# A change to a kernel

A Trainium2 kernel in raw Bass. Each change is traced through the code before it is run; then its result is given, and at the end why.

## The inputs

From the reference program:

~~~python
kernel_name = 'mk_flamingo_gated_d1_seqx_r2_308a24'
~~~

The reference program's inputs, by name, type and shape:

~~~text
x: float32 [4, 1024, 512]
ctx_768: float32 [4, 2048, 384]
g_xattn: float32 [1]
g_ffn: float32 [1]
L0_xattn_Wq: float32 [512, 512]
L0_xattn_bq: float32 [512]
L0_xattn_Wk: float32 [384, 512]
L0_xattn_bk: float32 [512]
L0_xattn_Wv: float32 [384, 512]
L0_xattn_bv: float32 [512]
L0_xattn_Wo: float32 [512, 512]
L0_xattn_bo: float32 [512]
L0_ffn_ln_gamma: float32 [512]
L0_ffn_ln_beta: float32 [512]
L0_ffn_fc1_q: int32 [512, 2048]
L0_ffn_fc1_scales: float32 [4, 2048]
L0_ffn_fc1_bias: float32 [2048]
L0_ffn_fc2_q: int32 [2048, 512]
L0_ffn_fc2_scales: float32 [16, 512]
L0_ffn_fc2_bias: float32 [512]
~~~

## The kernel

This version passes the check below. Parts that the changes do not touch are left out, as marked.

~~~python
from contextlib import ExitStack
import concourse.bass as bass
from concourse import mybir
ALU = mybir.AluOpType
ACT = mybir.ActivationFunctionType
AX_X = mybir.AxisListType.X
F32 = mybir.dt.float32
F32R = mybir.dt.float32r
I32 = mybir.dt.int32
P = 128
BANK = 512
HEADS = 16
D = 32
# ... lines 14 to 16 left out
def need(eng, sem, value):
    if isinstance(value, int) and value <= 0:
        return
    eng.wait_ge(sem, value)
# ... lines 21 to 23 left out
def at(base, slot, lag, unroll, total):
    item = unroll * base + (slot - lag)
    if isinstance(item, int) and not 0 <= item < total:
        return None
    return item
def run_steps(eng, step, total, unroll, first=1, last=0, tail=0):
    bodies = total // unroll
    for base in range(first):
        for slot in range(unroll):
            step(base, slot)
    with eng.Fori(first, bodies - last) as base:
        for slot in range(unroll):
            step(base, slot)
    for s in range((bodies - last) * unroll, total + tail):
        step(s // unroll, s % unroll)
# ... lines 39 to 41 left out
        self.ps = ctx.enter_context(nc.psum_tensor("ps", [P, 8, BANK], F32))
    def sb(self, ctx, name, shape, dt=F32):
        return ctx.enter_context(self.nc.sbuf_tensor(name, shape, dt))
    def sem(self, ctx, name):
        return ctx.enter_context(self.nc.semaphore(name))
# ... lines 47 to 54 left out
def project_queries(k, A, x, wq, bq, qT_d):
    nc, ps = k.nc, k.ps
    B, SQ, C = x.shape
    KT = C // P
    CH = B * SQ // BANK
    PER = SQ // BANK
    TT = BANK // P
    SCALE = float(D) ** -0.5
    x_rows = x.rearrange("b (t p) c -> (b t) p c", p=P)
    with ExitStack() as ctx:
        sb = lambda name, shape, dt=F32: k.sb(ctx, "pq_" + name, shape, dt)
        sem = lambda name: k.sem(ctx, "pq_" + name)
# ... lines 67 to 72 left out
        x_in = [sb(f"x_in{i}", [P, TT, C]) for i in range(2)]
# ... lines 74 to 91 left out
        norm_done = sem("norm_done")
# ... lines 93 to 191 left out
        def _(dve):
            def step(base, slot):
# ... lines 194 to 200 left out
                if (s := at(base, slot, 0, 2, CH)) is not None:
# ... lines 202 to 212 left out
                    for t in range(TT):
                        dve.tensor_scalar(x_in[slot][:, t, :], x_in[slot][:, t, :], meanvar[:, t, 0:1],
                                          rstd[:, t:t + 1], ALU.subtract, ALU.mult).then_inc(norm_done, 1)
                if (c := at(base, slot, 2, 2, CH)) is not None:
                    need(dve, q_stored[slot], 32 * base - 32)
                    for m in range(KT):
                        dve.wait_ge(qhi_done, KT * c + m + 1)
                        hi = q_hi[slot][:, m, :].bitcast(F32)
                        dve.scalar_tensor_tensor(q_lo[slot][:, m, :], ps[:, 4 + m, :], bias[:, m:m + 1], hi,
                                                 ALU.add, ALU.subtract).then_inc(qlo_done, 1)
                        need(dve, finite_done, KT * c + m)
                        dve.scalar_tensor_tensor(A["not_finite"][:, :], hi, 0.0, A["not_finite"][:, :], ALU.mult,
                                                 ALU.add).then_inc(finite_done, 1)
            dve.wait_ge(w_in, 32)
            dve.wait_ge(const, 6)
            dve.tensor_scalar(w[:, :, :], w[:, :, :], SCALE, None, ALU.mult).then_inc(setup, 1)
            dve.tensor_scalar(bias[:, :], bias_raw[:, :], SCALE, None, ALU.mult).then_inc(setup, 1)
# ... lines 230 to 234 left out
def project_keys_values(k, A, ctx_in, wk, bk, wv, bv, kT_d, v_d):
    nc, ps = k.nc, k.ps
    B, SK, CK = ctx_in.shape
    C = wk.shape[1]
    KT, MT = CK // P, C // P
    CH = B * SK // BANK
    PER = SK // BANK
    TT = BANK // P
    OUT = MT + TT
    rows = ctx_in.rearrange("b (t p) c -> (b t) p c", p=P)
    with ExitStack() as ctx:
        sb = lambda name, shape, dt=F32: k.sb(ctx, "kv_" + name, shape, dt)
        sem = lambda name: k.sem(ctx, "kv_" + name)
# ... lines 248 to 276 left out
        stored = [sem(f"stored{i}") for i in range(2)]
# ... lines 278 to 288 left out
        def _(sp):
            def step(base, slot):
# ... lines 291 to 295 left out
                if (c := at(base, slot, 1, PER, CH)) is not None:
# ... lines 297 to 300 left out
                    for part, kk in ((0, k_hi), (1, k_lo)):
                        dst = kT_d[part][bass.ds(C * batch, C), BANK * chunk:BANK * (chunk + 1)]
                        sp.dma_start(dst.rearrange("(m p) n -> p m n", p=P), kk[par][:, :, :].bitcast(F32)) \
                            .then_inc(stored[par], 16)
                    need(sp, v_done, TT * (c + 1))
                    dst = v_d[bass.ds(HEADS * batch, HEADS), :, TT * D * chunk:TT * D * (chunk + 1)]
                    sp.dma_start(dst.rearrange("h p n -> p h n"), v_out[par][:, :, :]).then_inc(stored[par], 16)
# ... lines 308 to 311 left out
            sp.dma_start(v_bias[:, :], bv.partition_broadcast(P)).then_inc(w_in, 16)
            run_steps(sp, step, CH, PER, first=1, tail=1)
            for i in range(2):
                sp.wait_ge(stored[i], 48 * (CH // 2))
# ... lines 316 to 355 left out
        def _(act):
            def step(base, slot):
                if (s := at(base, slot, 0, 2, CH)) is not None:
                    need(act, kv_done, OUT * (s - 1))
                    for kt in range(KT):
                        need(act, c_turned, KT * s + kt + 1)
                        act.activation(cT_hi[slot][:, kt, :], ps[:, kt, :], ACT.Identity).then_inc(chi_done, 1)
# ... lines 363 to 373 left out
        def _(dve):
            def step(base, slot):
# ... lines 376 to 381 left out
                if (c := at(base, slot, 1, 2, CH)) is not None:
                    par = (slot - 1) % 2
                    need(dve, stored[par], 48 * (base + (slot - 1) // 2))
                    for m in range(MT):
                        dve.wait_ge(khi_done, MT * c + m + 1)
                        hi = k_hi[par][:, m, :].bitcast(F32)
                        dve.scalar_tensor_tensor(k_lo[par][:, m, :], ps[:, 4 + m, :], k_bias[:, m:m + 1], hi,
                                                 ALU.add, ALU.subtract).then_inc(klo_done, 1)
                        need(dve, finite_done, MT * c + m)
                        dve.scalar_tensor_tensor(A["not_finite"][:, :], hi, 0.0, A["not_finite"][:, :], ALU.mult,
                                                 ALU.add).then_inc(finite_done, 1)
# ... lines 393 to 410 left out
            dve.tensor_reduce(ends[:, 3:4], A["not_finite"][:, :], AX_X, ALU.add).then_inc(path, 1)
# ... lines 412 to 418 left out
            dve.tensor_tensor(pick[:, 0:1], found[:, 0:1], found[:, 1:2], ALU.mult).then_inc(path, 1)
            dve.wait_ge(path, 7)
            dve.tensor_scalar(pick[:, 1:2], pick[:, 0:1], (0.99 * CLAMP / D) ** 2, None, ALU.is_gt).then_inc(path, 1)
            dve.tensor_scalar(pick[:, 2:3], found[:, 2:3], -CLAMP, CLAMP, ALU.mult, ALU.add).then_inc(path, 1)
            dve.wait_ge(path, 9)
            dve.tensor_tensor(A["clip_path"][:, :], pick[:, 1:2], found[:, 2:3], ALU.max).then_inc(path, 1)
            dve.wait_ge(path_pe, 2)
# ... lines 426 to 432 stand in the diff
    HALVES = SQ // BANK
    QT = BANK // P
    PER_HEAD = HALVES * QT
    UNROLL = 2 * PER_HEAD
# ... lines 437 to 444 stand in the diff
    assert SK == 4 * BANK and HALVES == 2 and KVT == 16
    def lagged(base, slot, lag):
        if at(base, slot, lag, UNROLL, STEPS) is None:
            return None, None
        return BODY * base + (slot - lag) // QT, (slot - lag) % QT
    def key_bank(lane, job):
        return 4 + (17 * lane + job) % 2
    with ExitStack() as ctx:
        sb = lambda name, shape, dt=F32: k.sb(ctx, "at_" + name, shape, dt)
        sem = lambda name: k.sem(ctx, "at_" + name)
        k_stack = [sb(f"k_stack{i}", [P, SK], F32R) for i in range(2)]
        q_stack = [sb(f"q_stack{i}", [P, SQ], F32R) for i in range(2)]
        v_head = [sb(f"v_head{i}", [P, KVT, D]) for i in range(2)]
        probT = [sb(f"probT{i}", [P, KVT, BANK]) for i in range(2)]
        gp_sum = [sb(f"gp_sum{i}", [P, 2, BANK]) for i in range(2)]
        total = sb("total", [P, 2, BANK])
        half_max = sb("half_max", [P, BODY * QT, 2])
# ... lines 462 to 469 stand in the diff
        clipped = sb("clipped", [P, 2 * BANK])
        wide = sb("wide", [P, 2, QT, P], F32R)
# ... lines 472 to 486 left out
        total_done = sem("total_done")
        pv_done = sem("pv_done")
# ... lines 489 to 496 stand in the diff
            with eng.If(clipping > 0):
                steps(eng, True)
            with eng.Else():
                steps(eng, False)
        @block.gpsimd
        def _(pool):
# ... lines 503 to 509 stand in the diff
                for i in range(1, GP_ADDS):
                    pool.wait_ge(exp_done, KVT * unit + 2 * i + 4)
                    pool.wait_ge(gp_added, GP_ADDS * unit + i)
                    pool.tensor_tensor(gp_sum[lane % 2][:, :, :], gp_sum[lane % 2][:, :, :],
                                       pairs[:, 2 * i + 2:2 * i + 4, :], ALU.add).then_inc(gp_added, 1)
            pool.memset(ones[:, :], 1.0).then_inc(const, 1)
# ... lines 516 to 518 left out
        def _(sp):
            def step(base, slot):
                if (n := at(base, slot, 0, 2, N_HEADS)) is not None:
                    need(sp, tile_done, HALVES * KVT * (n - 1))
                    r = bass.ds(D * n, D)
                    for g in range(3):
                        rows = slice(D * g, D * (g + 1))
                        sp.dma_start(q_stack[slot][rows, :].bitcast(F32), qT_d[g // 2][r, :]) \
                            .then_inc(qk_loaded[slot], 16)
                        sp.dma_start(k_stack[slot][rows, :].bitcast(F32), kT_d[g % 2][r, :]) \
                            .then_inc(qk_loaded[slot], 16)
# ... lines 530 to 536 stand in the diff
                rows = slice(P * (slot % PER_HEAD), P * (slot % PER_HEAD + 1))
                need(pe, max_done, 2 * (s - 1) + half + 1)
                for n in (2 * half, 2 * half + 1):
                    mm = pe.matmul(ps[:, n, :], q_stack[par][0:PARTS, rows],
                                   k_stack[par][0:PARTS, BANK * n:BANK * (n + 1)], start=True, stop=True)
                mm.then_inc(score_done, 1)
            def keys(base, slot, i):
                unit, r = lagged(base, slot, KEYS)
                if unit is None:
                    return
                lane = (slot - KEYS) // QT % BODY
                kv = 4 * r + i
                par, rows = lane // HALVES, PARTS if clipping else PARTS + 2
                if kv == 0:
                    pe.wait_ge(row_copied, unit + 1)
                if kv == KVT - 1:
                    if at(base, slot, KEYS - QT, UNROLL, STEPS) is not None:
                        pe.wait_ge(row_copied, unit + 2)
                else:
                    need(pe, exp_done, KVT * unit + kv - (0 if kv == ROW_AT else 1))
                q = BANK * (lane % HALVES)
                pe.matmul(ps[:, key_bank(lane, kv if kv < ROW_AT else kv + 1), :],
                          k_stack[par][0:rows, P * kv:P * (kv + 1)], q_stack[par][0:rows, q:q + BANK],
                          start=True, stop=True).then_inc(tile_done, 1)
            def turn_maxima(base, slot):
                if (slot - ROW) % QT or at(base, slot, ROW, UNROLL, STEPS) is None:
                    return
                unit, lane = BODY * base + (slot - ROW) // QT, (slot - ROW) // QT
                bank = key_bank(lane - 1, ROW_AT)
                pe.wait_ge(split_done, (5 if clipping else 3) * (unit + 1))
                need(pe, exp_done, KVT * (unit - 1) + ROW_AT - 1)
                for t in range(QT):
                    cols = slice(P * t, P * (t + 1))
                    if clipping:
                        for part in range(2):
                            mm = pe.matmul(ps[:, bank, cols], wide[:, part, t, :], ident_r[:, :],
                                           start=(part == 0), stop=(part == 1))
                    else:
                        mm = pe.matmul(ps[0:2, bank, cols], neg_hi[:, t, :], ident_r[:, :],
                                       start=True, stop=True)
                mm.then_inc(row_turned, 1)
            def values(base, slot):
# ... lines 579 to 583 left out
                pe.wait_ge(exp_done, KVT * unit + 4 * r + 4)
                if r == 0:
                    pe.wait_ge(v_loaded[head], 16 * (base if slot >= PV else base - 1) + 16)
                    need(pe, partial_done, unit)
                for g in range(4):
                    mm = pe.matmul(ps[D * g:D * (g + 1), 6, :], v_head[head][:, 4 * r + g, :],
                                   probT[lane % 2][:, 4 * r + g, :], start=(r == 0), stop=(r == QT - 1))
                if r == QT - 1:
                    mm.then_inc(pv_done, 1)
            def fold(base, slot):
                unit, r = lagged(base, slot, FOLD)
# ... lines 595 to 623 stand in the diff
            pe.wait_ge(const, 7)
            by_path(pe, pe_steps)
        def act_steps(act, clipping):
            def exps(base, slot, i):
                unit, r = lagged(base, slot, KEYS)
                if unit is None:
                    return
                lane = (slot - KEYS) // QT % BODY
                kv = 4 * r + i
# ... lines 633 to 639 stand in the diff
                else:
                    act.wait_ge(tile_done, KVT * unit + kv + 1)
                    src = ps[:, key_bank(lane, kv if kv < ROW_AT else kv + 1), :]
                act.activation(probT[lane % 2][:, kv, :], src, ACT.Exp).then_inc(exp_done, 1)
            def copy_maxima(base, slot):
                if (slot - ROW) % QT or at(base, slot, ROW, UNROLL, STEPS) is None:
# ... lines 646 to 649 left out
                if clipping:
                    need(act, shift_done, KVT * (unit - 1))
                    act.copy(neg_rows[lane % 2][:, :], ps[:, bank, :]).then_inc(row_copied, 1)
                else:
# ... lines 654 to 696 stand in the diff
                dst = half_max[:, slot, half:half + 1]
                src = ps[:, 2 * half:2 * half + 2, :].rearrange("p b n -> p (b n)")
                if clipping:
                    need(dve, max_done, 2 * s + half)
# ... lines 701 to 704 left out
            def split_maxima(base, slot):
                if (slot - ROW) % QT or at(base, slot, ROW, UNROLL, STEPS) is None:
                    return
                unit, first = BODY * base + (slot - ROW) // QT, (slot - ROW) % UNROLL
                n = 5 if clipping else 3
                pair = half_max[:, first:first + QT, :]
                dve.wait_ge(max_done, 2 * QT * (unit + 1))
# ... lines 712 to 719 left out
                dve.tensor_scalar(neg_hi[:, :, 0], row_max[:, :], -1.0, None, ALU.mult).then_inc(split_done, 1)
                dve.wait_ge(split_done, n * unit + 2)
                dve.scalar_tensor_tensor(neg_hi[:, :, 1], row_max[:, :], -1.0, neg_hi[:, :, 0].bitcast(F32),
                                         ALU.mult, ALU.subtract).then_inc(split_done, 1)
                if clipping:
                    dve.wait_ge(split_done, n * unit + 3)
                    for part in range(2):
                        dve.tensor_copy(wide[:, part, :, :], neg_hi[:, :, part:part + 1].bitcast(F32)
                                        .to_broadcast([P, QT, P])).then_inc(split_done, 1)
            def shift(base, slot, i):
# ... lines 730 to 741 left out
                dve.wait_ge(row_copied, unit + 1)
                dve.tensor_tensor(shifted[kv % 2][:, :], shifted[kv % 2][:, :], neg_rows[lane % 2][:, :],
                                  ALU.add).then_inc(shift_done, 1)
# ... lines 745 to 772 stand in the diff
                if s is not None:
                    maxima(slot, s, 0)
# ... lines 775 to 781 stand in the diff
                shift(base, slot, 3)
            run_steps(dve, step, STEPS, UNROLL, first=1, tail=GATHER)
        @block.vector
        def _(dve):
            dve.tensor_copy(ident_r[:, :], A["ident"][:, :]).then_inc(const, 1)
            dve.wait_ge(const, 3)
            for stack in k_stack:
                for n in range(SK // BANK // 2):
                    dve.tensor_copy(stack[PARTS:PARTS + 2, 2 * BANK * n:2 * BANK * (n + 1)].rearrange(
# ... lines 791 to 797 stand in the diff
    CH = B * SQ // BANK
    x_rows = x.rearrange("b (t p) c -> (b t) p c", p=P)
    PER = SQ // BANK
    with ExitStack() as ctx:
        sb = lambda name, shape, dt=F32: k.sb(ctx, "po_" + name, shape, dt)
        sem = lambda name: k.sem(ctx, "po_" + name)
        w_hi = sb("w_hi", [P, KT, C], F32R)
        w_lo = sb("w_lo", [P, KT, C], F32R)
# ... lines 806 to 829 stand in the diff
        out_done = sem("out_done")
        biased = sem("biased")
# ... lines 832 to 835 left out
        x1_stored = [sem(f"x1_stored{i}") for i in range(2)]
        end = sem("end")
# ... lines 838 to 843 stand in the diff
        PIECES = flat[0][0].shape[1] // BANK
        PER_STEP = 2 * PIECES // CH
        assert flat[1][0].shape[1] // BANK == PIECES and PIECES == PER_STEP * CH // 2
        def piece(c, j):
            if isinstance(c, int) and c < CH // 2:
# ... lines 849 to 853 left out
        def _(pool):
            def step(base, slot):
                if (s := at(base, slot, 0, 2, CH)) is not None:
                    pool.wait_ge(x_loaded[slot], 16 * base + 16 + (16 if slot else 0))
                    pool.tensor_tensor(x_in[slot][:, :, :], x_in[slot][:, :, :],
                                       bias[:, :].unsqueeze(1).to_broadcast([P, TT, C]), ALU.add).then_inc(biased, 1)
            pool.wait_ge(setup, 3)
            run_steps(pool, step, CH, 2, first=1)
        @block.sync
# ... lines 863 to 872 stand in the diff
                    need(sp, stat_done, TT * (s - 1))
                    sp.dma_start(x_in[slot][:, :, :], x_rows[bass.ds(TT * s, TT)].rearrange("t p c -> p t c")) \
                        .then_inc(x_loaded[slot], 16)
                if (c := at(base, slot, 1, 2, CH)) is not None:
                    par = (slot - 1) % 2
# ... lines 878 to 887 stand in the diff
        @block.tensor
        def _(pe):
            def step(base, slot):
                if (c := at(base, slot, 1, 2, CH)) is not None:
                    par = (slot - 1) % 2
                    pe.wait_ge(ohi_done, KT * c + KT)
                    pe.wait_ge(olo_done, KT * c + KT)
                    for t in range(TT):
# ... lines 896 to 901 left out
                        mm.then_inc(out_done, 1)
            pe.wait_ge(setup, 2)
            run_steps(pe, step, CH, 2, first=2, tail=1)
        @block.scalar
        def _(act):
# ... lines 907 to 915 stand in the diff
                        wait_alone(act, weight_done, n + 1, passed)
                        act.activation(flat[layer][0][:, cols], weight[j % 2][:, :], ACT.Identity).then_inc(whi_done, 1)
            load_w2(act)
            act.wait_ge(w_in, 48)
            act.activation(tanhs[:, :], gates[:, :], ACT.Tanh).then_inc(tanh_done, 1)
            run_steps(act, step, CH, 2, first=2)
# ... lines 922 to 926 left out
        def _(dve):
            def split(s, j):
                layer, cols = piece(s, j)
# ... lines 930 to 932 left out
            def restore(s, j):
                layer, cols = piece(s, j)
                if isinstance(s, int) and s in (0, CH // 2) and j == 0:
                    dve.wait_ge((w1_loaded, w2_loaded)[layer], 32)
                if j == 0 and isinstance(s, int) is False:
                    dve.wait_ge(w2_loaded, 32)
                need(dve, wlo_done, PER_STEP * s + j - 1)
                dve.scalar_tensor_tensor(weight[j % 2][:, :], codes[layer][:, cols], -ZERO_POINT, scales[layer][:, cols],
                                         ALU.add, ALU.mult) \
                    .then_inc(weight_done, 1)
                if j > 0:
                    split(s, j - 1)
                if j == PER_STEP - 1:
# ... lines 946 to 955 stand in the diff
                        restore(s, j)
                if (c := at(base, slot, 1, 2, CH)) is not None:
                    par = (slot - 1) % 2
                    dve.wait_ge(biased, c + 1)
                    for t in range(TT):
                        dve.wait_ge(out_done, TT * c + t + 1)
                        dve.scalar_tensor_tensor(x_in[par][:, t, :], ps[:, 4 + t, :], tanhs[:, 0:1],
                                                 x_in[par][:, t, :], ALU.mult, ALU.add).then_inc(x1_done, 1)
                    need(dve, mv_done, TT * c)
                    for t in range(TT):
                        dve.wait_ge(x1_done, TT * c + t + 1)
                        dve.bn_stats(stats[:, t, :], x_in[par][:, t, :]).then_inc(stat_done, 1)
                    need(dve, kept, c)
                    for t in range(TT):
                        wait_alone(dve, stat_done, TT * c + t + 1, passed)
# ... lines 971 to 976 stand in the diff
            dve.tensor_tensor(w_lo[:, :, :], w_stage[:, :, :], w_hi[:, :, :].bitcast(F32), ALU.subtract) \
                .then_inc(setup, 1)
            dve.wait_ge(tanh_done, 1)
            dve.wait_ge(w_in, 48)
            dve.tensor_scalar(bias[:, :], bias[:, :], tanhs[:, 0:1], None, ALU.mult).then_inc(setup, 1)
# ... lines 982 to 988 left out
            dve.reciprocal(small[:, 2, :], small[:, 1, :]).then_inc(end, 1)
            dve.wait_ge(end, 4)
            dve.tensor_tensor(small[:, 3, :], small[:, 0, :], small[:, 2, :], ALU.mult).then_inc(root, 1)
            dve.wait_ge(root, 2)
            dve.tensor_tensor(small[:, 4, :], small[:, 3, :], small[:, 2, :], ALU.mult).then_inc(end, 1)
            dve.wait_ge(root, 3)
            dve.reciprocal(small[:, 5, :], A["root2"][:, :]).then_inc(end, 1)
            dve.wait_ge(end, 6)
            dve.tensor_tensor(A["norm12"][:, :], small[:, 2, :], small[:, 5, :], ALU.mult).then_inc(end, 1)
            dve.tensor_scalar(A["keep2"][:, :], A["root2"][:, :], tanhs[:, 1:2], None, ALU.mult).then_inc(end, 1)
            dve.tensor_scalar(A["half_gate"][:, :], tanhs[:, 1:2], 0.5, None, ALU.mult).then_inc(end, 1)
def feed_forward(k, A, x1_d, w1, w2, gamma, beta, b1, b2, out):
    nc, ps = k.nc, k.ps
    R, _, C = x1_d.shape
    KT, TT = C // P, BANK // P
    F = w1[0].shape[2]
    FT = F // P
    CH = R // TT
    UNROLL = 2 * FT
    STEPS = CH * FT
    LAG = 2
    out_rows = out.rearrange("b (t p) c -> (b t) p c", p=P)
    with ExitStack() as ctx:
        sb = lambda name, shape, dt=F32: k.sb(ctx, "ff_" + name, shape, dt)
        sem = lambda name: k.sem(ctx, "ff_" + name)
# ... lines 1014 to 1018 left out
        x_in = [sb(f"x_in{i}", [P, TT, C]) for i in range(2)]
# ... lines 1020 to 1044 left out
        out_done = sem("out_done")
        out_stored = [sem(f"out_stored{i}") for i in range(2)]
        block = ctx.enter_context(nc.Block())
        def next_chunk(base, slot, ahead=0):
# ... lines 1049 to 1051 left out
        def _(sp):
            def step(base, slot):
                c = 2 * base + slot
                sp.wait_ge(out_done, TT * c + TT)
# ... lines 1056 to 1067 left out
            sp.dma_start(b2_raw[:, :], b2.partition_broadcast(P)).then_inc(c_in, 16)
# ... lines 1069 to 1081 left out
        def _(pe):
            def step(base, slot):
# ... lines 1084 to 1097 left out
                if (e := at(base, slot, LAG, UNROLL, STEPS)) is not None:
# ... lines 1099 to 1101 left out
                    for t in range(TT):
                        if f == 0:
                            need(pe, out_done, TT * (chunk - 1) + t + 1)
                        cols = slice(P * t, P * (t + 1))
# ... lines 1106 to 1133 left out
        def _(pool):
            def step(base, slot):
                c = 2 * base + slot
                pool.wait_ge(kept_done, TT * c + TT)
                pool.tensor_tensor(x_in[slot][:, :, :], x_in[slot][:, :, :],
                                   b2_half[:, :].unsqueeze(1).to_broadcast([P, TT, C]), ALU.add).then_inc(base_done, 1)
# ... lines 1140 to 1142 left out
        def _(dve):
            def coefs(par, loads, c):
# ... lines 1145 to 1147 left out
                for i, src in enumerate(("mean1", "norm12", "keep2")):
                    dve.tensor_copy(coef[:, i, :], A[src][:, bass.ds(TT * c, TT)]).then_inc(coef_done, 1)
            def norm(par, c, t):
# ... lines 1151 to 1153 left out
                dve.tensor_scalar(normed[:, t, :], x_in[par][:, t, :], coef[:, 0, t:t + 1], coef[:, 1, t:t + 1],
                                  ALU.subtract, ALU.mult).then_inc(normed_done, 1)
                dve.wait_ge(normed_done, TT * c + t + 1)
                dve.scalar_tensor_tensor(x_in[par][:, t, :], normed[:, t, :], coef[:, 2, t:t + 1],
                                         x_in[par][:, t, :], ALU.mult, ALU.add).then_inc(kept_done, 1)
# ... lines 1159 to 1166 left out
            def step(base, slot):
# ... lines 1168 to 1184 left out
                if (slot - LAG) % FT == FT - 1 and at(base, slot, LAG, UNROLL, STEPS) is not None:
# ... lines 1186 to 1189 left out
                    for t in range(TT):
                        dve.scalar_tensor_tensor(x_in[par][:, t, :], ps[:, t, :], A["half_gate"][:, 0:1],
                                                 x_in[par][:, t, :], ALU.mult, ALU.add).then_inc(out_done, 1)
            dve.wait_ge(c_in, 64)
            dve.tensor_scalar(b2_half[:, :], b2_raw[:, :], A["half_gate"][:, 0:1], None, ALU.mult).then_inc(setup, 1)
# ... lines 1195 to 1203 left out
def loader(raw, codes, scales, loaded):
    def load(eng):
        eng.dma_start(raw[1][:, :, :], codes.rearrange("(k p) n -> p k n", p=P)).then_inc(loaded, 16)
        eng.dma_start(raw[0][:, :], scales.rearrange("k n -> (k n)").partition_broadcast(P)).then_inc(loaded, 16)
    return load
def gated_cross_attention_block(nc, x, ctx_768, g_xattn, g_ffn, wq, bq, wk, bk, wv, bv, wo, bo,
                                ln_gamma, ln_beta, fc1_q, fc1_scales, fc1_bias, fc2_q, fc2_scales, fc2_bias, out):
    B, SQ, C = x.shape
    SK = ctx_768.shape[1]
    F = fc1_q.shape[1]
    ROWS = B * SQ // P
    def dram(name, shape):
        return nc.dram_tensor(name, shape, F32, kind="Internal").ap()
    qT_d = [dram(f"qT_{part}", (B * C, SQ)) for part in ("hi", "lo")]
# ... lines 1218 to 1223 stand in the diff
        A = {name: k.sb(ctx, name, shape, dt) for name, shape, dt in (
            ("ident", [P, P], F32), ("fold", [P, D], F32), ("clip_path", [1, 1], I32), ("clip_high", [P, 1], F32),
            ("clip_low", [P, 1], F32), ("mean1", [P, ROWS], F32), ("root2", [P, ROWS], F32),
            ("norm12", [P, ROWS], F32), ("keep2", [P, ROWS], F32), ("half_gate", [P, 1], F32))}
        with ExitStack() as bounds:
            A |= {name: k.sb(bounds, name, [P, BANK]) for name in ("q_sq_sum", "k_sq_sum", "not_finite")}
            project_queries(k, A, x, wq, bq, qT_d)
# ... lines 1231 to 1239 stand in the diff
        'L0_xattn_Wv', 'L0_xattn_bv', 'L0_xattn_Wo', 'L0_xattn_bo', 'L0_ffn_ln_gamma', 'L0_ffn_ln_beta',
        'L0_ffn_fc1_q', 'L0_ffn_fc1_scales', 'L0_ffn_fc1_bias', 'L0_ffn_fc2_q', 'L0_ffn_fc2_scales',
        'L0_ffn_fc2_bias']
# ... lines 1243 to 1254 left out
    for i, (shape, dtype) in enumerate(_OUTS):
# ... lines 1256 to 1261 left out
~~~

## The check

Each version is built for the chip and then run in the instruction-level simulator with its race detector on. The run must end, and the outputs must be finite and agree with the reference within bounds. A version can fail by a data race, a semaphore race, a deadlock, NaN or inf, wrong values, a read of memory that it has not written, or a refusal by the build. The simulator fills memory that was never written with NaN and refuses most reads of bytes that still belong to an earlier tile.

## Change 1, to the kernel above

~~~diff
--- before.py
+++ after.py
@@ -426,7 +426,7 @@
             dve.tensor_copy(A["clip_high"][:, :], ps[:, 1, 0:1]).then_inc(path, 1)
             dve.wait_ge(path, 11)
             dve.tensor_scalar(A["clip_low"][:, :], A["clip_high"][:, :], -1.0, None, ALU.mult).then_inc(path, 1)
-def attend(k, A, shape, qT_d, kT_d, v_d, oT_d, load_w1):
+def attend(k, A, shape, qT_d, kT_d, v_d, oT_d, sum_d, load_w1):
     nc, ps = k.nc, k.ps
     B, SQ, SK = shape
     N_HEADS = B * HEADS
@@ -437,8 +437,7 @@
     BODY = UNROLL // QT
     STEPS = N_HEADS * PER_HEAD
     KVT = SK // P
-    ROW, KEYS, PV, PART, FOLD, GATHER = 4, 5, 6, 9, 12, 13
-    NORM_SLOT, STORE_SLOT = 10, 12
+    ROW, KEYS, PV, PART, FOLD, GATHER = 4, 5, 6, 9, 12, 14
     GP_ADDS = 5
     PARTS = 3 * D
     ROW_AT = KVT - 2
@@ -462,8 +461,7 @@
         row_max = sb("row_max", [P, QT])
         neg_hi = sb("neg_hi", [P, QT, 2], F32R)
         partial = sb("partial", [P, BANK])
-        gathered = [sb(name, [P, BANK]) for name in ("o_raw", "sum_a", "sum_b")]
-        o_out = sb("o_out", [P, BANK])
+        result = [sb(f"result{i}", [P, BANK]) for i in range(2)]
         ident_r = sb("ident_r", [P, P], F32R)
         ones = sb("ones", [P, D])
         ones_wide = sb("ones_wide", [P, BANK])
@@ -489,8 +487,7 @@
         partial_done = sem("partial_done")
         fold_done = sem("fold_done")
         gather_done = sem("gather_done")
-        norm_done = sem("norm_done")
-        o_stored = sem("o_stored")
+        stored = [sem(f"stored{i}") for i in range(2)]
         block = ctx.enter_context(nc.Block())
         def by_path(eng, steps):
             clipping = eng.value_load(A["clip_path"][0:1, 0:1], min_val=0, max_val=1)
@@ -503,7 +500,7 @@
             def step(base, lane):
                 unit = BODY * base + lane
                 pairs = probT[lane % 2]
-                need(pool, total_done, 2 * (unit - 1))
+                need(pool, fold_done, unit - 1)
                 pool.wait_ge(exp_done, KVT * unit + 4)
                 pool.tensor_tensor(gp_sum[lane % 2][:, :, :], pairs[:, 0:2, :], pairs[:, 2:4, :], ALU.add) \
                     .then_inc(gp_added, 1)
@@ -530,7 +527,17 @@
                     need(sp, pv_done, HALVES * (n - 1))
                     sp.dma_start(v_head[slot][:, :, :].rearrange("p t d -> p (t d)"),
                                  v_d[bass.ds(n, 1)].rearrange("h p n -> (h p) n")).then_inc(v_loaded[slot], 16)
-            run_steps(sp, step, N_HEADS, 2, first=2)
+                if (n := at(base, slot, 2, 2, N_HEADS)) is not None:
+                    for half in range(HALVES):
+                        sp.wait_ge(gather_done, HALVES * n + half + 1)
+                        cols = slice(BANK * half, BANK * (half + 1))
+                        sp.dma_start(oT_d[bass.ds(D * n, D), cols], result[half][0:D, :]).then_inc(stored[half], 16)
+                        for i in range(3):
+                            sp.dma_start(sum_d[i][bass.ds(n, 1), cols], result[half][D * (i + 1):D * (i + 1) + 1, :]) \
+                                .then_inc(stored[half], 16)
+            run_steps(sp, step, N_HEADS, 2, first=2, tail=2)
+            for half in range(HALVES):
+                sp.wait_ge(stored[half], 64 * N_HEADS)
         def pe_steps(pe, clipping):
             def scores(slot, s, half):
                 par = slot // PER_HEAD
@@ -595,29 +602,28 @@
                 if unit is None or r:
                     return
                 lane = (slot - FOLD) // QT % BODY
-                need(pe, gather_done, 3 * unit)
+                need(pe, gather_done, unit)
                 pe.wait_ge(partial_done, unit + 1)
                 pe.wait_ge(total_done, 2 * unit + 2)
-                for i, (a, b) in enumerate(((A["fold"], partial[:, :]), (ones, total[:, 0, :]),
-                                            (ones, total[:, 1, :]))):
-                    g = (lane + i) % 4
+                for g, (a, b) in enumerate(((A["fold"], partial[:, :]), (ones, total[:, 0, :]), (ones, total[:, 1, :]),
+                                            (ones, gp_sum[lane % 2][:, 1, :]))):
                     mm = pe.matmul(ps[D * g:D * (g + 1), 7, :], a[:, :], b, start=True, stop=True)
                 mm.then_inc(fold_done, 1)
             def step(base, slot):
                 s = at(base, slot, 0, UNROLL, STEPS)
+                keys(base, slot, 0)
                 if s is not None:
                     if slot % PER_HEAD == 0:
                         pe.wait_ge(qk_loaded[slot // PER_HEAD], 96 * base + 96)
                     scores(slot, s, 0)
-                keys(base, slot, 0)
+                keys(base, slot, 1)
                 values(base, slot)
-                keys(base, slot, 1)
+                turn_maxima(base, slot)
+                keys(base, slot, 2)
                 if s is not None:
                     scores(slot, s, 1)
-                turn_maxima(base, slot)
-                keys(base, slot, 2)
+                keys(base, slot, 3)
                 fold(base, slot)
-                keys(base, slot, 3)
             run_steps(pe, step, STEPS, UNROLL, first=1, tail=GATHER)
         @block.tensor
         def _(pe):
@@ -633,7 +639,7 @@
                 if kv == 0:
                     need(act, pv_done, unit - 1)
                     need(act, gp_added, GP_ADDS * (unit - 1))
-                    need(act, total_done, 2 * (unit - 1))
+                    need(act, total_done, 2 * (unit - 1) - 1)
                 if clipping:
                     act.wait_ge(shift_done, KVT * unit + kv + 1)
                     src = shifted[kv % 2][:, :]
@@ -654,43 +660,27 @@
                     q = BANK * (lane % HALVES)
                     act.activation(q_stack[lane // HALVES][PARTS:PARTS + 2, q:q + BANK],
                                    ps[0:2, bank, :], ACT.Identity).then_inc(row_copied, 1)
-            def gather(base, slot, i):
-                unit, r = lagged(base, slot, GATHER)
-                if unit is None or r:
-                    return
-                lane = (slot - GATHER) // QT % BODY
-                g = (lane + i) % 4
-                act.wait_ge(fold_done, unit + 1)
-                if lane == 0 and slot >= GATHER:
-                    need(act, norm_done, 3 * base)
-                act.copy(gathered[i][D * lane:D * (lane + 1), :], ps[D * g:D * (g + 1), 7, :]).then_inc(gather_done, 1)
             def step(base, slot):
                 exps(base, slot, 0)
-                gather(base, slot, 0)
                 exps(base, slot, 1)
-                gather(base, slot, 1)
                 if (slot - PART) % QT == 0 and at(base, slot, PART, UNROLL, STEPS) is not None:
                     unit = BODY * base + (slot - PART) // QT
                     act.wait_ge(pv_done, unit + 1)
                     need(act, fold_done, unit)
                     act.copy(partial[:, :], ps[:, 6, :]).then_inc(partial_done, 1)
                 copy_maxima(base, slot)
+                if (slot - GATHER) % QT == 0 and at(base, slot, GATHER, UNROLL, STEPS) is not None:
+                    unit, lane = BODY * base + (slot - GATHER) // QT, (slot - GATHER) // QT
+                    act.wait_ge(fold_done, unit + 1)
+                    need(act, stored[lane % 2], 64 * (2 * base + lane // HALVES))
+                    act.copy(result[lane % 2][:, :], ps[:, 7, :]).then_inc(gather_done, 1)
                 exps(base, slot, 2)
-                gather(base, slot, 2)
                 exps(base, slot, 3)
-                if slot == STORE_SLOT and (not isinstance(base, int) or base > 0):
-                    act.wait_ge(norm_done, 3 * base)
-                    for lane in range(BODY):
-                        rows = bass.ds(2 * D * base - 2 * D + D * (lane // HALVES), D)
-                        half = BANK * (lane % HALVES)
-                        act.dma_start(oT_d[rows, half:half + BANK], o_out[D * lane:D * (lane + 1), :]) \
-                            .then_inc(o_stored, 16)
             run_steps(act, step, STEPS, UNROLL, first=1, tail=GATHER)
         @block.scalar
         def _(act):
             load_w1(act)
             by_path(act, act_steps)
-            act.wait_ge(o_stored, 16 * BODY * (STEPS // UNROLL))
         def dve_steps(dve, clipping):
             def maxima(slot, s, half):
                 dve.wait_ge(score_done, 2 * s + half + 1)
@@ -745,28 +735,17 @@
             def totals(base, slot):
                 if (slot - PART) % QT == 0 and at(base, slot, PART, UNROLL, STEPS) is not None:
                     unit, lane = BODY * base + (slot - PART) // QT, (slot - PART) // QT
-                    pairs = probT[lane % 2]
+                    last = probT[lane % 2][:, KVT - 4:KVT, :]
                     dve.wait_ge(exp_done, KVT * unit + KVT)
                     need(dve, fold_done, unit)
-                    dve.tensor_tensor(total[:, :, :], pairs[:, KVT - 4:KVT - 2, :], pairs[:, KVT - 2:KVT, :],
-                                      ALU.add).then_inc(total_done, 1)
+                    dve.tensor_tensor(total[:, :, :], last[:, 0:2, :], last[:, 2:4, :], ALU.add) \
+                        .then_inc(total_done, 1)
                 if (slot - FOLD + 1) % QT == 0 and at(base, slot, FOLD - 1, UNROLL, STEPS) is not None:
                     unit, lane = BODY * base + (slot - FOLD + 1) // QT, (slot - FOLD + 1) // QT
                     dve.wait_ge(gp_added, GP_ADDS * unit + GP_ADDS)
                     dve.wait_ge(total_done, 2 * unit + 1)
-                    dve.tensor_tensor(total[:, :, :], total[:, :, :], gp_sum[lane % 2][:, :, :], ALU.add) \
+                    dve.tensor_tensor(total[:, 0, :], total[:, 0, :], gp_sum[lane % 2][:, 0, :], ALU.add) \
                         .then_inc(total_done, 1)
-            def normalise(base, slot):
-                if slot != NORM_SLOT or (isinstance(base, int) and base == 0):
-                    return
-                o_raw, sum_a, sum_b = gathered
-                dve.wait_ge(gather_done, 3 * BODY * base)
-                dve.tensor_tensor(sum_a[:, :], sum_a[:, :], sum_b[:, :], ALU.add).then_inc(norm_done, 1)
-                dve.wait_ge(norm_done, 3 * base - 2)
-                dve.reciprocal(sum_a[:, :], sum_a[:, :]).then_inc(norm_done, 1)
-                dve.wait_ge(norm_done, 3 * base - 1)
-                need(dve, o_stored, 16 * BODY * (base - 1))
-                dve.tensor_tensor(o_out[:, :], o_raw[:, :], sum_a[:, :], ALU.mult).then_inc(norm_done, 1)
             def step(base, slot):
                 s = at(base, slot, 0, UNROLL, STEPS)
                 split_maxima(base, slot)
@@ -775,7 +754,6 @@
                 shift(base, slot, 0)
                 shift(base, slot, 1)
                 totals(base, slot)
-                normalise(base, slot)
                 if s is not None:
                     maxima(slot, s, 1)
                 shift(base, slot, 2)
@@ -791,7 +769,7 @@
                         "p (a n) -> p a n", a=2), ones_wide[PARTS:PARTS + 2, :].unsqueeze(1)
                         .to_broadcast([2, 2, BANK])).then_inc(const, 1)
             by_path(dve, dve_steps)
-def project_out(k, A, x, oT_d, wo, bo, g_attn, g_ffn, x1_d, raws, weights, load_w2, w1_loaded, w2_loaded):
+def project_out(k, A, x, oT_d, sum_d, inv_d, wo, bo, g_attn, g_ffn, x1_d, raws, weights, load_w2, w1_loaded, w2_loaded):
     nc, ps = k.nc, k.ps
     B, SQ, C = x.shape
     KT, TT = C // P, BANK // P
@@ -806,24 +784,29 @@
         gates = sb("gates", [P, 2])
         tanhs = sb("tanhs", [P, 2])
         bias = sb("bias", [P, C])
-        oT_in = sb("oT_in", [P, KT, BANK])
+        with ExitStack() as first:
+            oT_in = [k.sb(first, f"po_oT_in{i}", [P, KT, BANK]) for i in range(2)]
+        oT_lo = [sb(f"oT_lo{i}", [P, KT, BANK], F32R) for i in range(2)]
+        inverse = sb("inverse", [P, KT, BANK])
         x_in = [sb(f"x_in{i}", [P, TT, C]) for i in range(2)]
         weight = [sb(f"weight{i}", [P, BANK]) for i in range(2)]
         oT_hi = [sb(f"oT_hi{i}", [P, KT, BANK], F32R) for i in range(2)]
-        oT_lo = [sb(f"oT_lo{i}", [P, KT, BANK], F32R) for i in range(2)]
         eps = sb("eps", [P, 1])
         stats = sb("stats", [P, TT, 6])
         meanvar = sb("meanvar", [P, TT, 2])
         mv_all = sb("mv_all", [P, CH * TT, 2])
         small = weight[0][:, 0:6 * CH * TT].rearrange("p (i n) -> p i n", i=6)
         w_in = sem("w_in")
+        sums_in = sem("sums_in")
+        inverted = sem("inverted")
+        div_done = sem("div_done")
         weight_done = sem("weight_done")
         whi_done = sem("whi_done")
         wlo_done = sem("wlo_done")
         tanh_done = sem("tanh_done")
         setup = sem("setup")
         passed = sem("passed")
-        o_loaded = sem("o_loaded")
+        o_loaded = [sem(f"o_loaded{i}") for i in range(2)]
         x_loaded = [sem(f"x_loaded{i}") for i in range(2)]
         ohi_done = sem("ohi_done")
         olo_done = sem("olo_done")
@@ -838,6 +821,8 @@
         root = sem("root")
         block = ctx.enter_context(nc.Block())
         w_stage = x_in[1]
+        sums = x_in[0]
+        assert B * HEADS * SQ == P * BANK and C == BANK
         flat = [[w[part][:, :, :].rearrange("p k n -> p (k n)") for part in range(2)] for w in weights]
         scales = [raw[0] for raw in raws]
         codes = [raw[1][:, :, :].rearrange("p k n -> p (k n)") for raw in raws]
@@ -863,10 +848,14 @@
         def _(sp):
             def step(base, slot):
                 if (s := at(base, slot, 0, 2, CH)) is not None:
-                    need(sp, ohi_done, KT * s)
-                    need(sp, olo_done, KT * s)
-                    sp.dma_start(oT_in[:, :, :], oT_d[bass.ds(C * base, C), BANK * slot:BANK * (slot + 1)]
-                                 .rearrange("(k p) n -> p k n", p=P)).then_inc(o_loaded, 16)
+                    need(sp, out_done, TT * (s - 1))
+                    sp.dma_start(oT_in[slot][:, :, :], oT_d[bass.ds(C * base, C), BANK * slot:BANK * (slot + 1)]
+                                 .rearrange("(k p) n -> p k n", p=P)).then_inc(o_loaded[slot], 16)
+                    need(sp, div_done, KT * s)
+                    for g in range(P // D):
+                        heads = inv_d[bass.ds(HEADS * base, HEADS), BANK * slot:BANK * (slot + 1)]
+                        sp.dma_start(inverse[D * g:D * (g + 1), :, :], heads.rearrange("(k g) n -> g k n", g=P // D)[g]
+                                     .partition_broadcast(D)).then_inc(o_loaded[slot], 16)
                     if slot == 1:
                         need(sp, setup, 3)
                     need(sp, x1_stored[slot], 16 * base)
@@ -878,10 +867,15 @@
                     sp.wait_ge(x1_done, TT * c + TT)
                     sp.dma_start(x1_d[bass.ds(TT * c, TT)].rearrange("t p c -> p t c"), x_in[par][:, :, :]) \
                         .then_inc(x1_stored[par], 16)
+            for i in range(3):
+                sp.dma_start(sums[:, i, :], sum_d[i].rearrange("h (a n) -> (h a) n", n=BANK)).then_inc(sums_in, 16)
             sp.dma_start(w_stage[:, :, :], wo.rearrange("(k p) n -> p k n", p=P)).then_inc(x_loaded[1], 16)
             sp.dma_start(gates[:, 0:1], g_attn.partition_broadcast(P)).then_inc(w_in, 16)
             sp.dma_start(gates[:, 1:2], g_ffn.partition_broadcast(P)).then_inc(w_in, 16)
             sp.dma_start(bias[:, :], bo.partition_broadcast(P)).then_inc(w_in, 16)
+            sp.wait_ge(inverted, 3)
+            sp.dma_start(inv_d.rearrange("h (a n) -> (h a) n", n=BANK), sums[:, 0, :]).then_inc(sums_in, 16)
+            sp.wait_ge(sums_in, 64)
             run_steps(sp, step, CH, 2, first=1, tail=1)
             for i in range(2):
                 sp.wait_ge(x1_stored[i], 16 * (CH // 2))
@@ -907,9 +901,9 @@
             def step(base, slot):
                 if (s := at(base, slot, 0, 2, CH)) is not None:
                     need(act, out_done, TT * (s - 1))
-                    act.wait_ge(o_loaded, 16 * s + 16)
                     for kt in range(KT):
-                        act.activation(oT_hi[slot][:, kt, :], oT_in[:, kt, :], ACT.Identity).then_inc(ohi_done, 1)
+                        act.wait_ge(div_done, KT * s + kt + 1)
+                        act.activation(oT_hi[slot][:, kt, :], oT_in[slot][:, kt, :], ACT.Identity).then_inc(ohi_done, 1)
                     for j in range(PER_STEP):
                         n = PER_STEP * s + j
                         layer, cols = piece(s, j)
@@ -946,10 +940,13 @@
                     split(s, j)
             def step(base, slot):
                 if (s := at(base, slot, 0, 2, CH)) is not None:
-                    need(dve, out_done, TT * (s - 1))
+                    dve.wait_ge(o_loaded[slot], 80 * base + 80)
+                    for kt in range(KT):
+                        dve.tensor_tensor(oT_in[slot][:, kt, :], oT_in[slot][:, kt, :], inverse[:, kt, :],
+                                          ALU.mult).then_inc(div_done, 1)
                     for kt in range(KT):
                         dve.wait_ge(ohi_done, KT * s + kt + 1)
-                        dve.tensor_tensor(oT_lo[slot][:, kt, :], oT_in[:, kt, :], oT_hi[slot][:, kt, :].bitcast(F32),
+                        dve.tensor_tensor(oT_lo[slot][:, kt, :], oT_in[slot][:, kt, :], oT_hi[slot][:, kt, :].bitcast(F32),
                                           ALU.subtract).then_inc(olo_done, 1)
                 if (s := at(base, slot, 0, 2, CH)) is not None:
                     for j in range(PER_STEP):
@@ -971,6 +968,12 @@
                         dve.bn_aggr(meanvar[:, t, :], stats[:, t, :]).then_inc(mv_done, 1)
                     dve.wait_ge(mv_done, TT * c + TT)
                     dve.tensor_copy(mv_all[:, bass.ds(TT * c, TT), :], meanvar[:, :, :]).then_inc(kept, 1)
+            dve.wait_ge(sums_in, 48)
+            dve.tensor_tensor(sums[:, 0, :], sums[:, 0, :], sums[:, 1, :], ALU.add).then_inc(inverted, 1)
+            dve.wait_ge(inverted, 1)
+            dve.tensor_tensor(sums[:, 0, :], sums[:, 0, :], sums[:, 2, :], ALU.add).then_inc(inverted, 1)
+            dve.wait_ge(inverted, 2)
+            dve.reciprocal(sums[:, 0, :], sums[:, 0, :]).then_inc(inverted, 1)
             dve.wait_ge(x_loaded[1], 16)
             dve.tensor_copy(w_hi[:, :, :], w_stage[:, :, :]).then_inc(setup, 1)
             dve.wait_ge(setup, 1)
@@ -1218,6 +1221,8 @@
     kT_d = [dram(f"kT_{part}", (B * C, SK)) for part in ("hi", "lo")]
     v_d = dram("v_heads", (B * HEADS, P, SK // P * D))
     oT_d = dram("oT", (B * C, SQ))
+    sum_d = [dram(f"sums{i}", (B * HEADS, SQ)) for i in range(3)]
+    inv_d = dram("inverse_sums", (B * HEADS, SQ))
     x1_d = dram("x1", (ROWS, P, C))
     with ExitStack() as ctx:
         k = Core(nc, ctx)
@@ -1231,9 +1236,9 @@
             project_keys_values(k, A, ctx_768, wk, bk, wv, bv, kT_d, v_d)
         w1_raw, w1 = weight_space(k, ctx, "w1", C // P, F)
         w1_loaded, w2_loaded = k.sem(ctx, "w1_loaded"), k.sem(ctx, "w2_loaded")
-        attend(k, A, (B, SQ, SK), qT_d, kT_d, v_d, oT_d, loader(w1_raw, fc1_q, fc1_scales, w1_loaded))
+        attend(k, A, (B, SQ, SK), qT_d, kT_d, v_d, oT_d, sum_d, loader(w1_raw, fc1_q, fc1_scales, w1_loaded))
         w2_raw, w2 = weight_space(k, ctx, "w2", F // P, C)
-        project_out(k, A, x, oT_d, wo, bo, g_xattn, g_ffn, x1_d, (w1_raw, w2_raw), (w1, w2),
+        project_out(k, A, x, oT_d, sum_d, inv_d, wo, bo, g_xattn, g_ffn, x1_d, (w1_raw, w2_raw), (w1, w2),
                     loader(w2_raw, fc2_q, fc2_scales, w2_loaded), w1_loaded, w2_loaded)
         feed_forward(k, A, x1_d, w1, w2, ln_gamma, ln_beta, fc1_bias, fc2_bias, out)
 _INS = ['x', 'ctx_768', 'g_xattn', 'g_ffn', 'L0_xattn_Wq', 'L0_xattn_bq', 'L0_xattn_Wk', 'L0_xattn_bk',
~~~

### Trace

1. Hunks in order.
- `attend` gains `sum_d`. GATHER goes 13→14, and NORM_SLOT and STORE_SLOT go.
- `gathered` and `o_out` become `result[2]`. Semaphores `norm_done` and `o_stored` become `stored[2]`.
- Pool: the guard on `gp_sum` becomes `fold_done, unit - 1`.
- SP: stores head n at lag 2, four DMAs per half, with a final wait.
- PE: `fold` writes four column groups of bank 7, and the step is reordered.
- ACT: the `total_done` threshold drops by 1, and one bank-7 copy replaces `gather`.
- DVE: the second total adds only plane 0, and `normalise` goes.
- `project_out`: `oT_in` is allocated in a closed stack, with new `inverse`, `sums = x_in[0]`, `sums_in`, `inverted`, `div_done`, `o_loaded[2]`.
- SP, ACT and DVE there divide after loading. The caller adds `sum_d` and `inv_d`.

2. Constants. QT=4, HALVES=2, PER_HEAD=8, UNROLL=16, BODY=4, KVT=16, SQ=1024. The new assert `B * HEADS * SQ == P * BANK` gives B=4 if it holds. Then N_HEADS=64, STEPS=512, CH=8, KT=4. The asserted C=512 agrees with HEADS·D=512.

3. Is the denominator whole? Pool sums kv 0..11 into two planes (`0:2`+`2:4`, then `2i+2` for i=1..4). DVE sums kv 12..15 into two planes, then adds gp plane 0 to total plane 0. Fold multiplies ones by total 0, total 1 and gp plane 1. The three rows together cover all 16 kv, each once.

4. May PE read `gp_sum` while Pool rewrites it? PE waits `total_done` 2u+2, and the DVE op behind that count waited `gp_added` 5u+5, so Pool's sums are done. Pool at unit u+2 waits `fold_done` u+1, the count after fold u. Both sides are ordered.

5. Is ACT's lower threshold enough? At unit u it rewrites probT of u-2. DVE's only read there is the first total, increment 2(u-2)+1 = 2u-3, and the new value is 2(u-1)-1 = 2u-3. The second total does not touch probT. For unit 1 the value is -1 and `need` skips it. Exact.

6. Bank 7. Fold u waits `gather_done` u, one increment per unit. It writes partitions 0..127 in four 32-row groups. ACT waits `fold_done` u+1 and copies all 128. No row is stale, and the two engines never meet in the bank.

7. Lane arithmetic of the copy. Slots 2, 6, 10, 14 give lanes -3, -2, -1, 0. Slot 2: unit 4b-3, half 1, head 2b-2, and `2 * base + lane // 2` = 2b-2. Slot 6: half 0, head 2b-1, value 2b-1. Slot 10: half 1, value 2b-1. Slot 14: 2b. All ask for the stores of every earlier head in that half. First trip: only slot 14 passes `at`. Last: step 522 is base 32 slot 10, unit 127, inside 526.

8. `stored`: 4 DMAs × 16 = 64 per head and half. The next group waits `gather_done`, whose copy waited for the previous full 64, so groups never overlap on one semaphore. The final wait of 64·64=4096 matches 64 heads.

9. Can SP's new waits starve the loads? SP step s issues load s, then waits for unit 2s-3's copy, which sits at ACT step 4(2s-3)+14 = 8s+2. Load s+1 is first needed at PE step 8s+8. Conversely, the copy of head h half 0 (step 8h+14) waits for the store of h-1, issued after load h+1. That load needs tiles and pv of head h-1, finished at steps 8h+4 and 8h+5. No cycle. Tail bases give n=62 and 63.

10. Does PE's reorder break banks 4/5? At slot 4v+4 the previous unit's keys are 12..15. Order: key 12, key 13, turn (job 14), key 14 (job 15), key 15. Turn reuses key 12's bank and waits 13 exps, key 14 waits 14, and key 15 waits `row_copied`. Job order is kept.

11. Deadlock on the clipped path? DVE's `maxima(…,1)` waits for scores half 1, now after turn and keys 2. Those need exps 12 and 13, fed by shifts 0 and 1, which DVE does before maxima 1. ACT does exps 0 and 1 before the partial copy, whose `pv_done` comes from `values`, ahead of the turn. The remaining waits reach earlier steps or work placed ahead in the same step. Pool unit u waits for fold u-2 at PE step 4u+4, which needs Pool only through unit u-2. It advances.

12. `oT_in` is freed, then `oT_lo` is allocated with the same two sizes. Does the overlap corrupt? Taken as oT_lo[i] on oT_in[i], the subtraction is in place on identical elements. ACT reads plane kt, then `ohi_done` lets DVE overwrite it. PE reads lo, and SP's reload of s waits `out_done` 4(s-1), PE finished with s-2. DVE dropped its own `out_done` wait, but its `o_loaded[slot]` wait carries it. If the slots did not alias, the same waits would still suffice. Every read follows a write under its own name.

13. `inverse` is single. The reload for s waits `div_done` 4s, all products of s-1. Each slot receives 5×16=80, matching `80 * base + 80`. Row k·128+p belongs to head 4k+p//32; source `(k g) n -> g k n` at g lands on partitions 32g.. with heads 4k+g. Values match. Source repetition is allowed in a DMA per the Trainium skill's DMA page.

14. `sums`: three loads give 48, DVE waits, and its three ops are chained by `inverted` 1 and 2. SP waits 3, stores inv_d and waits 64 before any reload of x_in[0] or read of inv_d. `(h a) n` gives 64×2=128 rows on both sides. `sum_d` was fully waited in `attend`.

15. Cycle in `project_out`? SP s=1 needs `div_done` 4, from DVE s=0 after setup, whose w_in and x_loaded[1] DMAs precede SP's `inverted` wait. At s=3 SP needs `out_done` 8, and PE chunk 1 needs lo of s=1 and the banks DVE drained at step 1. Whatever PE's left-out bank wait asks exactly is not printed. No printed loop closes.

16. Space: `attend` loses four 2 KiB buffers for two. `project_out` swaps 8 KiB for 8 KiB, as lo shares the freed space. No removed name is still used in a printed line.

17. Weighing: no printed line shows a fault. The riskiest access is DVE writing `oT_lo` over `oT_in`. It is closed by `dve.wait_ge(ohi_done, KT * s + kt + 1)` and, for the reload, by `need(sp, out_done, TT * (s - 1))`. What doubt remains concerns builder acceptance of the broadcast view and of the released handle. The forecast is a pass.

Verdict before the run: it passes the check (chance of passing: 83 in 100).

### Result

The version passed the check.

## Why change 1 passed

A near version failed with a semaphore race:

~~~text
SemaphoreRace: Activation (I-6304) waits for semaphore $161 at_stored >= 64, which can be met by SP (I-3147) (incremented it to 16), SP (I-3148) (incremented it to 32), SP (I-3149) (incremented it to 48), SP (I-3150) (incremented it to 64) and also by SP (I-3152) (incremented it to 80), SP (I-3153) (incremented it to 96), SP (I-3154) (incremented it to 112), SP (I-3155) (incremented it to 128): on hardware the wait may pass after either.
~~~

From that version to this one:

~~~diff
--- before.py
+++ after.py
@@ -488,5 +488,5 @@
         fold_done = sem("fold_done")
         gather_done = sem("gather_done")
-        stored = sem("stored")
+        stored = [sem(f"stored{i}") for i in range(2)]
         block = ctx.enter_context(nc.Block())
         def by_path(eng, steps):
@@ -532,10 +532,11 @@
                         sp.wait_ge(gather_done, HALVES * n + half + 1)
                         cols = slice(BANK * half, BANK * (half + 1))
-                        sp.dma_start(oT_d[bass.ds(D * n, D), cols], result[half][0:D, :]).then_inc(stored, 16)
+                        sp.dma_start(oT_d[bass.ds(D * n, D), cols], result[half][0:D, :]).then_inc(stored[half], 16)
                         for i in range(3):
                             sp.dma_start(sum_d[i][bass.ds(n, 1), cols], result[half][D * (i + 1):D * (i + 1) + 1, :]) \
-                                .then_inc(stored, 16)
+                                .then_inc(stored[half], 16)
             run_steps(sp, step, N_HEADS, 2, first=2, tail=2)
-            sp.wait_ge(stored, 64 * HALVES * N_HEADS)
+            for half in range(HALVES):
+                sp.wait_ge(stored[half], 64 * N_HEADS)
         def pe_steps(pe, clipping):
             def scores(slot, s, half):
@@ -672,5 +673,5 @@
                     unit, lane = BODY * base + (slot - GATHER) // QT, (slot - GATHER) // QT
                     act.wait_ge(fold_done, unit + 1)
-                    need(act, stored, 64 * (unit - 1))
+                    need(act, stored[lane % 2], 64 * (2 * base + lane // HALVES))
                     act.copy(result[lane % 2][:, :], ps[:, 7, :]).then_inc(gather_done, 1)
                 exps(base, slot, 2)
@@ -806,5 +807,5 @@
         setup = sem("setup")
         passed = sem("passed")
-        o_loaded = sem("o_loaded")
+        o_loaded = [sem(f"o_loaded{i}") for i in range(2)]
         x_loaded = [sem(f"x_loaded{i}") for i in range(2)]
         ohi_done = sem("ohi_done")
@@ -850,10 +851,10 @@
                     need(sp, out_done, TT * (s - 1))
                     sp.dma_start(oT_in[slot][:, :, :], oT_d[bass.ds(C * base, C), BANK * slot:BANK * (slot + 1)]
-                                 .rearrange("(k p) n -> p k n", p=P)).then_inc(o_loaded, 16)
+                                 .rearrange("(k p) n -> p k n", p=P)).then_inc(o_loaded[slot], 16)
                     need(sp, div_done, KT * s)
                     for g in range(P // D):
                         heads = inv_d[bass.ds(HEADS * base, HEADS), BANK * slot:BANK * (slot + 1)]
                         sp.dma_start(inverse[D * g:D * (g + 1), :, :], heads.rearrange("(k g) n -> g k n", g=P // D)[g]
-                                     .partition_broadcast(D)).then_inc(o_loaded, 16)
+                                     .partition_broadcast(D)).then_inc(o_loaded[slot], 16)
                     if slot == 1:
                         need(sp, setup, 3)
@@ -940,5 +941,5 @@
             def step(base, slot):
                 if (s := at(base, slot, 0, 2, CH)) is not None:
-                    dve.wait_ge(o_loaded, 80 * s + 80)
+                    dve.wait_ge(o_loaded[slot], 80 * base + 80)
                     for kt in range(KT):
                         dve.tensor_tensor(oT_in[slot][:, kt, :], oT_in[slot][:, kt, :], inverse[:, kt, :],
~~~

The riskiest place is the guard on reusing `result`. Per head SP issues two groups of four DMAs, one group per half, with only `sp.wait_ge(gather_done, HALVES * n + half + 1)` between them. In the near version both groups raised one `stored`, while ACT waited `need(act, stored, 64 * (unit - 1))`. The message shows `at_stored >= 64` reachable by four increments to 64 and by four more to 128. ACT's copy for the other half goes to the other buffer and does not wait for the first half's stores, so both groups can be in flight. The DMA page says that DMAs sharing one semaphore can fill each other's count, so 64 need not mean that half 0 has been stored, and ACT could overwrite `result[0]`.

The passing version uses `stored[half]` with `need(act, stored[lane % 2], 64 * (2 * base + lane // HALVES))`. Within one half, head h's group follows a `gather_done` whose copy waited for the full 64·h, so only one group is in flight per semaphore. The four DMAs of a group may finish in any order, since the threshold is the group's total.

`o_loaded` was split the same way: `oT_in[1]` for chunk 1 can load while chunk 0's `inverse` loads are still in flight; from chunk 2 on, SP's `x1_done` wait of the step before comes after DVE's `o_loaded` wait for the previous chunk. The message does not name that semaphore; a fault there is likely, not run.

On a chip. No chip run of this version is shown, and a pass in the simulator leaves that open.

The trace in hindsight. Step 8 decided it: "groups never overlap on one semaphore", with 64 per head and half, and 64·64=4096 at the end. Step 7's values for slots 2, 6, 10 and 14 recount correctly. Step 12 says "`oT_in` is freed, then `oT_lo` is allocated"; that is the printed order, and its aliasing was left conditional. Step 14 says DVE's "three ops are chained by `inverted` 1 and 2", which holds. Step 13 counts 80 per slot but never asks whether two chunks' loads overlap: `need(sp, div_done, KT * s)` precedes the next inverse loads, not the `oT_in` load, so per-slot semaphores matter. Step 17 ranks the `oT_lo` overlap above the store counts. Step 15 rested on PE's left-out lines. The pass settles, for the simulator, the doubts on the broadcast view and the released handle.

To carry over. When DMA stores from two alternating buffers are guarded by counts, check that each wait's threshold is the full total of every DMA that can be in flight on that semaphore, leaving out those ordered after the wait or after the increments that it counts; one semaphore per buffer, with the buffer's reuse waiting for its full group, gives that.
